# A change to a kernel

A Trainium2 kernel in raw Bass. Each change is traced through the code before it is run; then its result is given, and at the end why.

## The inputs

The reference program's inputs, by name, type and shape:

~~~text
x: float32 [1250, 512]
src: int32 [40000]
dst: int32 [40000]
L0_gnn_Wk: float32 [512, 256]
L0_gnn_bk: float32 [256]
L0_gnn_Wq: float32 [512, 256]
L0_gnn_bq: float32 [256]
L0_gnn_Wv: float32 [512, 256]
L0_gnn_bv: float32 [256]
L0_gnn_Wa: float32 [256, 512]
L0_gnn_ba: float32 [512]
L0_gnn_Wf: float32 [512, 512]
L0_gnn_bf: float32 [512]
L0_mix_Wq: float32 [512, 512]
L0_mix_bq: float32 [512]
L0_mix_Wk: float32 [512, 512]
L0_mix_bk: float32 [512]
L0_mix_Wv: float32 [512, 512]
L0_mix_bv: float32 [512]
L0_mix_Wo: float32 [512, 512]
L0_mix_bo: float32 [512]
L0_ffn_ln1_g: float32 [512]
L0_ffn_ln1_b: float32 [512]
L0_ffn_Wr: float32 [512, 64]
L0_ffn_codebook: float32 [64, 64]
L0_ffn_W1: float32 [64, 512, 256]
L0_ffn_b1: float32 [64, 256]
L0_ffn_W2: float32 [64, 256, 512]
L0_ffn_b2: float32 [64, 512]
L0_ffn_Ws1: float32 [512, 1024]
L0_ffn_bs1: float32 [1024]
L0_ffn_Ws2: float32 [1024, 512]
L0_ffn_bs2: float32 [512]
L0_ffn_ffln_g: float32 [512]
L0_ffn_ffln_b: float32 [512]
L0_ffn_Wf1: float32 [512, 256]
L0_ffn_bf1: float32 [256]
L0_ffn_Wf2: float32 [256, 512]
L0_ffn_bf2: float32 [512]
~~~

## The kernel

This version passes the check below. Parts that the changes do not touch are left out, as marked.

~~~python
from contextlib import ExitStack
import numpy as np
import concourse.bass as bass
from concourse import mybir
F32 = mybir.dt.float32
F32R = mybir.dt.float32r
BF16 = mybir.dt.bfloat16
F16 = mybir.dt.float16
I32 = mybir.dt.int32
U32 = mybir.dt.uint32
ALU = mybir.AluOpType
ACT = mybir.ActivationFunctionType
AX = mybir.AxisListType
N, D, P = 1250, 512, 125
T = N // P
KD = D // 128
# ... lines 17 to 20 left out
E, TOPK, DFF, DSH = 64, 2, 256, 1024
B = 128
RANKS = -(-N // B) * B
U = 4
# ... lines 25 to 27 left out
CHUNKS = [(0, 500), (500, 500), (1000, 250)]
# ... lines 29 to 32 left out
COLS = {}
for _name, _n in (("mbq", 4), ("gbq", 2), ("gbk", 2), ("ba", 4), ("bs1", 8), ("bf1", 2), ("g1", 4),
                  ("b1ln", 4), ("gf", 4), ("bfln", 4), ("eb1", 2 * E)):
    COLS[_name] = (sum(n for _, n in COLS.values()), _n)
NCOLS = sum(n for _, n in COLS.values())
ROWS = {"mbk": 0, "mbv": 1, "mbo": 2, "gbf": 3, "bs2": 4, "bf2": 5, "gbv": 6}
class Turns:
# ... lines 40 to 45 left out
    def bank(self, name, i):
        return self.place[name][i] % RING
    def filled(self, name, i):
        return self.place[name][i] + 1
    def read(self, g):
        return self.who[g], self.who[:g + 1].count(self.who[g])
    def group_read(self, name, i):
        return self.read(self.place[name][i])
TURNS = Turns([
# ... lines 55 to 57 left out
    ("mix_o", ["dve"] * 20),
    ("moT", ["act"] * 10),
    ("mix_wo", ["dve"] * 10),
    ("gnn_qk", ["act"] * 12),
# ... lines 62 to 76 stand in the diff
        eng.wait_ge(sem, value)
def block_kernel(nc, A, out):
    ctx = ExitStack()
    with ctx:
# ... lines 81 to 84 left out
        def sem(name):
            return ctx.enter_context(nc.semaphore(name))
# ... lines 87 to 92 left out
        ident = keep("ident", [128, 128], F32)
        cols = keep("cols", [128, NCOLS], F32)
        rows = keep("rows", [128, len(ROWS), D], F32)
        XR = keep("XR", [P, T, D], F32)
        st = keep("st", [P, T, 6], F32)
        mv = keep("mv", [P, T, 2], F32)
        mv2 = keep("mv2", [P, T, 2], F32)
        rs = keep("rs", [P, T], F32)
        eps = keep("eps", [P, 1], F32)
        Wr_s = keep("Wr_s", [128, KD, E], F32)
        cbT_s = keep("cbT_s", [E, E], F32)
        b2_s = keep("b2_s", [E, D], F32)
# ... lines 105 to 107 left out
        wtop = keep("wtop", [P, T, TOPK], F32)
# ... lines 109 to 164 left out
        tf = ph("tf", [P, 2, D], F32, 30)
        yz = ph("yz", [P, T, D], F32, 102)
        HM = ph("HM", [P, T, D], F32, 20)
        hT = ph("hT", [128, KD, N], F32, 60)
        Ws1_s = ph("Ws1_s", [128, KD, DSH], F32, 80)
        Ws2_s = ph("Ws2_s", [128, DSH // 128, D], F32, 0)
        hsT = ph("hsT", [128, 2, DSH // 128, 250], F32, 96)
        Wf1_s = ph("Wf1_s", [128, KD, DFF], F32, 16)
        Wf2_s = ph("Wf2_s", [128, 2, D], F32, 112)
# ... lines 174 to 180 left out
        combT = ph("combT", [E, N], F32, 54)
# ... lines 182 to 196 left out
        Yt = ph("Yt", [P, 2, TOPK, D], F32, 80)
        fz = ph("fz", [P, 2, D], F32, 88)
        fT = ph("fT", [128, KD, N], F32, 60)
        f1T = ph("f1T", [128, 2, N], F32, 96)
        outS = ph("outS", [P, 2, D], F32, 92)
        ps = ctx.enter_context(nc.psum_tensor("ps", [128, 8 * 512], F32))
        def bank(b, n, p=128, off=0):
            return ps[0:p, b * 512 + off:b * 512 + off + n]
# ... lines 205 to 217 left out
        ws1_in, ws2_in, wf1_in, wf2_in = sem("ws1_in"), sem("ws2_in"), sem("wf1_in"), sem("wf2_in")
        st_in = [sem(f"st_in{i}") for i in range(4)]
        w_in = [sem(f"w_in{u}") for u in range(U)]
        consts = sem("consts")
# ... lines 222 to 227 stand in the diff
        tk_made, ek_made, kf_made = sem("tk_made"), sem("ek_made"), sem("kf_made")
        kv_summed, kvb_made = sem("kv_summed"), sem("kvb_made")
        kv_used = sem("kv_used")
        split_made = sem("split_made")
# ... lines 232 to 244 left out
        y_made, z_made, z_out = sem("y_made"), sem("z_made"), sem("z_out")
# ... lines 246 to 253 left out
        yt_in = [sem(f"yt_in{i}") for i in range(2)]
        yt_used, fz_made = sem("yt_used"), sem("fz_made")
# ... lines 256 to 258 left out
        def col(name, i, n=1, p=128):
            o = COLS[name][0] + i
            return cols[0:p, o:o + n]
        def row(name, n=D):
            return rows[0:P, ROWS[name], 0:n]
        def in_range(group):
            return nc.s_assert_within(group, 0, EC // EG - 1, skip_runtime_bounds_check_because=
                                      "first group + count is at most the number of groups, as made on VectorE")
        @blk.sync
        def _(sp):
# ... lines 269 to 272 left out
            for j, w in enumerate(("mWqT", "mWkT", "mWvT")):
# ... lines 274 to 277 left out
            for j, w in enumerate(("gWq", "gWk", "gWv")):
# ... lines 279 to 281 left out
            sp.dma_start(b2_s[:, :], A["b2"]).then_inc(small_in, 16)
# ... lines 283 to 288 left out
            sp.wait_ge(filled, TURNS.filled("mix_o", 19))
            for j, w in enumerate(("src", "dst")):
# ... lines 291 to 303 left out
            sp.wait_ge(filled, TURNS.filled("gnn_f", 9))
            sp.dma_start(Ws2_s[:, :, :], A["Ws2"].rearrange("(k p) n -> p k n", p=128)).then_inc(ws2_in, 16)
            sp.dma_start(Wf1_s[:, :, :], A["Wf1"].rearrange("(p k) n -> p k n", k=KD)).then_inc(wf1_in, 16)
            sp.dma_start(Ws1_s[:, :, :], A["Ws1"].rearrange("(p k) n -> p k n", k=KD)).then_inc(ws1_in, 16)
# ... lines 308 to 319 left out
            sp.dma_start(Wf2_s[:, :, :], A["Wf2"].rearrange("(p k) n -> p k n", k=2)).then_inc(wf2_in, 16)
# ... lines 321 to 323 left out
            for t in range(T):
                if t >= 2:
                    sp.wait_ge(yt_used, t - 1)
                sp.dma_start(Yt[:, t % 2], y_v[t]).then_inc(yt_in[t % 2], 16)
# ... lines 328 to 334 left out
        def _(gp):
            nc.gpsimd.memset(ident[:, :], 0.0)
            nc.gpsimd.memset(eps[:, :], 1e-5)
# ... lines 338 to 340 left out
            nc.gpsimd.affine_select(out=ident[:, :], in_=ident[:, :], compare_op=ALU.not_equal, fill=1.0,
# ... lines 342 to 344 left out
            for t in range(T):
                gp.wait_ge(xn_made, t + 1)
                nc.gpsimd.tensor_tensor(XR[:, t, :], xs[:, t, :], xn[:, t, :], ALU.add)
            gp.drain()
            for t in range(T):
                nc.gpsimd.tensor_tensor(XR[:, t, :], XR[:, t, :], row("mbo"), ALU.add)
            gp.drain().then_inc(xr_made, 1)
            gp.wait_ge(act_read, TURNS.group_read("xnT", 8)[1])
            gp.wait_ge(dve_read, TURNS.group_read("xnT", 9)[1])
            nc.gpsimd.memset(vt[:, :, :, 128:129], 1.0)
            gp.drain().then_inc(consts, 1)
            gp.wait_ge(filled, TURNS.filled("mix_o", 19))
# ... lines 357 to 379 left out
            for b, (lo_b, n_b) in enumerate(at_range):
# ... lines 381 to 386 left out
            for i in range(4):
                gp.wait_ge(qk_out[i], 32)
            nc.gpsimd.memset(C[:, :, N:NQ], 0.0)
# ... lines 390 to 406 stand in the diff
            nc.gpsimd.memset(ones[:, :], 1.0)
            gp.drain()
            nc.gpsimd.tensor_copy(iotaE[:, :], iotaE_i[:, :])
            nc.gpsimd.affine_select(out=ltri[:, :], in_=ones[:, :], compare_op=ALU.is_gt, fill=0.0,
# ... lines 411 to 416 stand in the diff
                for t in range(T):
                    gp.indirect_dma_start(
                        out=list_d, out_offset=bass.IndirectOffsetOnAxis(ap=posi[:, k, t:t + 1], axis=0),
                        in_=toki[:, k, t:t + 1], in_offset=None).then_inc(list_made, 16)
            gp.wait_ge(list_made, 16 * TOPK * T)
            gp.wait_ge(dve_read, TURNS.group_read("rank", 2)[1])
# ... lines 423 to 426 left out
            def wait_alone(s, value, j=0):
                gp.wait_ge(s, value)
                nc.gpsimd.tensor_tensor(carry[:, j, :], eps[0:1, :], eps[0:1, :], ALU.add)
# ... lines 430 to 485 left out
        def _(v):
            V_ = nc.vector
            def reads(name, i):
                v.wait_ge(filled, TURNS.filled(name, i))
            def stats(src, mvt, tiles):
                for t in tiles:
                    V_.bn_stats(st[:, t, :], src[:, t, :])
                v.drain()
                for t in tiles:
                    V_.bn_aggr(mvt[:, t, :], st[:, t, :])
                v.drain().then_inc(ln_var, 1)
            def inverse_std(count):
                v.wait_ge(ln_std, count)
                V_.reciprocal(rs[:, :], rs[:, :])
                v.drain()
            def normalise(dst, src, mvt, t):
                return V_.tensor_scalar(dst, src, mvt[:, t, 0:1], rs[:, t:t + 1], ALU.subtract, ALU.mult)
# ... lines 503 to 507 left out
            for t in range(T):
                normalise(xn[:, t, :], xs[:, t, :], mv, t).then_inc(xn_made, 1)
            for t in range(1, T, 2):
                reads("xnT", t)
                V_.tensor_copy(xnT[:, :, t * P:t * P + P],
                               bank(TURNS.bank("xnT", t), 4 * P).rearrange("p (k n) -> p k n", k=4)).then_inc(dve_read, 1)
            for m in range(KD):
                for c, (o, n) in enumerate(CHUNKS):
                    i = 3 * m + c
                    v.wait_ge(feat_q, i + 1)
                    V_.scalar_tensor_tensor(qT[:, m, o:o + n], eq[:, i % 2, 0:n], 1.0, rq[:, i % 2, 0:n],
                                            ALU.min, ALU.add).then_inc(qT_made, 1)
# ... lines 520 to 522 left out
            for t in range(T):
                reads("mix_kv", 2 * t)
                V_.tensor_tensor(tk[:, t % 2, :], bank(TURNS.bank("mix_kv", 2 * t), D, P), row("mbk"), ALU.add).then_inc(dve_read, 1)
# ... lines 526 to 530 left out
                V_.tensor_tensor(vt[:, t % 2, :, 0:128], bank(TURNS.bank("mix_kv", 2 * t + 1), D, P).rearrange("p (k n) -> p k n", k=KD),
                                 row("mbv").rearrange("p (k n) -> p k n", k=KD), ALU.add).then_inc(dve_read, 1)
# ... lines 533 to 539 left out
            for p in range(KD):
                src = ps[:, (6 + p // 2) * 512 + (p % 2) * 129:(6 + p // 2) * 512 + (p % 2) * 129 + 129]
# ... lines 542 to 546 left out
            v.wait_ge(xr_made, 1)
            for t in range(T):
# ... lines 549 to 557 left out
                for i in range(2):
                    V_.tensor_tensor(mo[:, t, 256 * i:256 * i + 256].rearrange("p (k h d) -> p k h d", k=2, h=2),
                                     pairs[i][:, :, 0:128].rearrange("p k (h d) -> p k h d", h=2),
                                     zt[:, t % 2, 4 * i:4 * i + 4].rearrange("p (k h) -> p k h", k=2).unsqueeze(3).to_broadcast([P, 2, 2, 64]),
                                     ALU.mult).then_inc(dve_read, 1)
            for t in range(T):
                reads("mix_wo", t)
                V_.tensor_tensor(XR[:, t, :], bank(TURNS.bank("mix_wo", t), D, P), XR[:, t, :], ALU.add).then_inc(dve_read, 1)
# ... lines 566 to 570 left out
            for i in range(4):
                v.wait_ge(act_read, TURNS.group_read("gnn_qk", 3 * i + 2)[1])
# ... lines 573 to 579 left out
            for t in range(T):
                reads("gnn_v", t)
                V_.tensor_tensor(V[:, t, :, 0:3:2, :], bank(TURNS.bank("gnn_v", t), HEADS * DK, P).rearrange("p (h j d) -> p h j d", j=2, d=DK),
                                 row("gbv", HEADS * DK).rearrange("p (h j d) -> p h j d", j=2, d=DK), ALU.add).then_inc(dve_read, 1)
# ... lines 584 to 589 left out
            V_.tensor_tensor(ov[:, 2, :], ov[:, 0, :], ov[:, 1, :], ALU.mult)
            v.drain()
            V_.tensor_tensor(ov[:, 0, :], ov[:, 2, :], gi[:, 0, :], ALU.mult)
            V_.tensor_tensor(ov[:, 1, :], ov[:, 2, :], gi[:, 1, :], ALU.mult)
# ... lines 594 to 598 left out
            V_.tensor_scalar(lo, lo, -1.0, float(EC // EG), ALU.mult, ALU.add)
            v.drain()
            V_.tensor_scalar(lim[:, 4:5], hi, -1.0, None, ALU.add)
# ... lines 602 to 610 left out
            for b, (lo_b, n_b) in enumerate(at_range):
# ... lines 612 to 619 left out
            def keep_heads(i, step):
                if step == 0:
                    v.wait_ge(den_kept, i + 1)
                if step < 4:
                    a, o = step // 2, (step % 2) * (PIECE // 2)
                    V_.reciprocal(rden[:, a, o:o + PIECE // 2], rden[:, a, o:o + PIECE // 2])
# ... lines 626 to 631 left out
                V_.scalar_tensor_tensor(aggT[32 * (h % 4):32 * (h % 4) + 32, h // 4, o:o + HALF].rearrange("p (a n) -> p a n", a=2),
                                        sums_of(i, 96 * j, 32), 0.0, rden[32 * j + 32:32 * j + 64, :, :], ALU.max, ALU.mult)
                if step == 5:
                    v.drain().then_inc(head_kept, 1)
            for n in range(HEADS * 2 * T):
# ... lines 637 to 639 left out
                    v.wait_ge(att_used, n // 2 - 1)
                o = (i % 2) * HALF
                V_.tensor_tensor(att[:, n % 4, :, :], scores_of(n), C[:, s, o:o + HALF].rearrange("p (a n) -> p a n", a=2), ALU.mult).then_inc(att_made, 1)
                if n % 2 and i >= 1 and 1 <= s <= 6:
# ... lines 644 to 665 stand in the diff
                V_.tensor_scalar(prob[:, 5 * i:5 * i + 5, :], bank(TURNS.bank("logit", i), 5 * E, P).rearrange("p (t e) -> p t e", t=5),
                                 1 / 0.7, None, ALU.mult).then_inc(dve_read, 1)
            v.drain()
            V_.tensor_reduce(sm[:, 0, :], prob[:, :, :], axis=AX.X, op=ALU.max)
            v.drain()
            V_.tensor_scalar(sm[:, 0, :], sm[:, 0, :], -1.0, None, ALU.mult)
            v.drain().then_inc(lmax_made, 1)
            v.wait_ge(prob_exp, T)
            V_.reciprocal(sm[:, 1, :], sm[:, 1, :])
            v.drain()
            V_.tensor_tensor(prob[:, :, :], prob[:, :, :], sm[:, 1, :].unsqueeze(2).to_broadcast([P, T, E]), ALU.mult)
# ... lines 677 to 682 left out
            V_.tensor_tensor(sm[:, 2, :].unsqueeze(2), top8[:, :, 0:1], top8[:, :, 1:2], ALU.add)
            v.drain()
            V_.reciprocal(sm[:, 2, :], sm[:, 2, :])
# ... lines 686 to 688 left out
            V_.tensor_tensor(wtop[:, :, :], top8[:, :, 0:TOPK], sm[:, 2, :].unsqueeze(2).to_broadcast([P, T, TOPK]), ALU.mult)
# ... lines 690 to 693 left out
            V_.tensor_tensor(Mb[:, :, :], M1[:, :, :], M2[:, :, :], ALU.add)
            v.drain().then_inc(m_made, 1)
            V_.tensor_tensor(prob[:, :, :], M1[:, :, :], wtop[:, :, 0:1].to_broadcast([P, T, E]), ALU.mult)
            V_.tensor_tensor(tmpr[:, :, :], M2[:, :, :], wtop[:, :, 1:2].to_broadcast([P, T, E]), ALU.mult)
            v.drain()
            V_.tensor_tensor(prob[:, :, :], prob[:, :, :], tmpr[:, :, :], ALU.add)
            v.drain()
            V_.tensor_scalar(prob[:, :, :], prob[:, :, :], 4.0, None, ALU.mult)
            v.drain().then_inc(comb_made, 1)
            for i in range(2):
                reads("rank", i)
                V_.tensor_copy(rankS[:, 5 * i:5 * i + 5, :], bank(TURNS.bank("rank", i), 5 * E, P).rearrange("p (t e) -> p t e", t=5)).then_inc(dve_read, 1)
            reads("rank", 2)
            V_.tensor_reduce(sm[0:1, 5, 0:1], bank(TURNS.bank("rank", 2), E, 1), axis=AX.X, op=ALU.max).then_inc(dve_read, 1)
            v.drain()
            for k, M in ((0, M1), (1, M2)):
                V_.tensor_tensor(tmpr[:, :, :], M[:, :, :], rankS[:, :, :], ALU.mult)
                v.drain()
                V_.tensor_reduce(sm[:, 6 + k, :], tmpr[:, :, :], axis=AX.X, op=ALU.add)
                v.drain()
                V_.scalar_tensor_tensor(posf[:, k, :], sm[:, 6 + k, :], float(E), sm[:, 3 + k, :], ALU.mult, ALU.add)
# ... lines 715 to 717 left out
            V_.tensor_scalar(sm[0:1, 5, 1:2], sm[0:1, 5, 0:1], float(B - 1), None, ALU.add)
            v.drain()
            V_.tensor_copy(rounds[:, :], sm[0:1, 5, 1:2])
            v.drain()
            V_.tensor_single_scalar(rounds[:, :], rounds[:, :], B.bit_length() - 1, ALU.logical_shift_right)
            v.drain().then_inc(round_made, 1)
# ... lines 724 to 732 stand in the diff
                if not isinstance(r, int):
                    v.wait_ge(zg_in[U - 1], 16 * (GROUPS + 1) * r)
                V_.tensor_single_scalar(gat[:, :], lst[:, :], 1, ALU.logical_shift_right)
                v.drain().then_inc(gat_made, 1)
                def group(g, first):
                    for u in range(U):
# ... lines 739 to 741 left out
                        for k in range(KD):
                            i = V_.tensor_scalar(hgT[:, u % 2, k, :], bank(u % 2, B, 128, k * B), col("g1", k), col("b1ln", k), ALU.mult, ALU.add)
                        i.then_inc(tr_read, 1)
                group(0, True)
                with v.Fori(1, GROUPS) as g:
                    group(g, False)
            v.wait_ge(cols_in, 16)
            one_round(0)
# ... lines 750 to 777 stand in the diff
            def reads(name, i):
                a.wait_ge(filled, TURNS.filled(name, i))
            def std(mvt, count):
                a.wait_ge(ln_var, count)
                S_.activation(rs[:, :].unsqueeze(2), mvt[:, :, 1:2], ACT.Sqrt, bias=eps[:, :]).then_inc(ln_std, 1)
            std(mv, 1)
            for t in range(0, T, 2):
                reads("xnT", t)
                S_.copy(xnT[:, :, t * P:t * P + P], bank(TURNS.bank("xnT", t), 4 * P).rearrange("p (k n) -> p k n", k=4)).then_inc(act_read, 1)
            a.wait_ge(cols_in, 16)
            for m in range(KD):
                for c, (o, n) in enumerate(CHUNKS):
                    i = 3 * m + c
                    reads("mix_q", i)
# ... lines 792 to 794 left out
                    S_.activation(eq[:, i % 2, 0:n], b, ACT.Exp, bias=col("mbq", m))
                    S_.activation(rq[:, i % 2, 0:n], b, ACT.Relu, bias=col("mbq", m)).then_inc(act_read, 1)
                    a.drain().then_inc(feat_q, 1)
            a.wait_ge(qT_made, 12)
            for t in range(T):
# ... lines 800 to 802 left out
                S_.activation(ek[:, t % 2, :], tk[:, t % 2, :], ACT.Exp).then_inc(ek_made, 1)
            for t in range(T):
                reads("moT", t)
                S_.copy(moT[:, :, t * P:t * P + P], bank(TURNS.bank("moT", t), 4 * P).rearrange("p (k n) -> p k n", k=4)).then_inc(act_read, 1)
            for i in range(4):
                for c, (o, n) in enumerate(CHUNKS):
                    reads("gnn_qk", 3 * i + c)
                    if i >= 2 and c == 0:
                        a.wait_ge(split_made, i - 1)
                    S_.activation(fqk[:, i % 2, o:o + n], bank(TURNS.bank("gnn_qk", 3 * i + c), n), ACT.Identity,
                                  bias=col("gbq" if i < 2 else "gbk", i % 2)).then_inc(act_read, 1)
            a.wait_ge(filled, TURNS.filled("gnn_v", 9))
            a.wait_ge(range_made, 1)
            at_range = [a.value_load(ranges[b:b + 1, 1:2], min_val=1, max_val=EC // EG) for b in range(T)]
            def keep_counts(b):
                a.wait_ge(c_sum, b + 1)
                S_.copy(C[:, b, 0:N], ps[0:P, (b % 2) * 1536:(b % 2) * 1536 + N]).then_inc(c_kept, 1)
            for b, n_b in enumerate(at_range):
                if b == 0:
                    a.drain().then_inc(dA_used[0], 1)
                with a.Fori(0, n_b) as g:
                    a.drain()
                    a.wait_ge(dA_made[b], g + 1)
                    S_.activation(sqA[:, :, :], dA[:, :, :], ACT.Square).then_inc(dA_used[b], 1)
                    a.drain()
                    for j in range(EG):
                        a.wait_ge(oh_used[b], g * EG + j + 1)
                        S_.activation(ohA[:, j, :], sqA[:, j, :], ACT.Relu, bias=1.0, scale=-1.0).then_inc(ohA_made[b], 1)
# ... lines 831 to 835 left out
            def keep_den(i):
# ... lines 837 to 839 left out
                S_.activation(rden[:, :, :], sums_of(i, 0, 128), ACT.Identity, bias=tiny[:, :]).then_inc(den_kept, 1)
            for n in range(HEADS * 2 * T):
# ... lines 842 to 844 left out
                S_.activation(b, b, ACT.Exp, scale=float(DK) ** -0.5).then_inc(s_exp, 1)
                if s == 1 and n % 2 == 0 and i >= 1:
                    keep_den(i - 1)
            keep_den(HEADS - 1)
            for m in range(KD):
                for c, (o, n) in enumerate(CHUNKS):
# ... lines 851 to 859 stand in the diff
                                      bias=col("b1ln", k), scale=col("g1", k))
                i.then_inc(act_read, 1)
            for c, (o, n) in enumerate(CHUNKS):
                reads("rT", c)
                S_.copy(rTs[:, o:o + n], bank(TURNS.bank("rT", c), n, E)).then_inc(act_read, 1)
# ... lines 865 to 882 stand in the diff
                n = E * r + U * g + u
                a.wait_ge(h_done, n + 1)
                at_least(a, e_done, n - 1)
                for m in range(2):
                    i = S_.activation(ehT[:, u % 2, m, :], bank(2 + u % 2, B, 128, m * B), ACT.Silu,
                                      bias=cols[:, bass.ds(COLS["eb1"][0] + m + 2 * (U * g + u), 1)])
                i.then_inc(h_read, 1)
            def result(r, g, u):
# ... lines 891 to 893 left out
                S_.copy(eo[:, u, :], bank(4 + u % 2, D)).then_inc(e_read, 1)
            def one_round(r):
                def group(g, first):
                    for u in range(U):
                        hidden(r, g, u)
# ... lines 899 to 905 left out
                    group(g, False)
                result(r, GROUPS - 1, U - 1)
            one_round(0)
# ... lines 909 to 926 stand in the diff
            def turn(name, i):
                g = TURNS.place[name][i]
                if g >= RING:
                    who, count = TURNS.read(g - RING)
                    pe.wait_ge(act_read if who == "act" else dve_read, count)
                return TURNS.bank(name, i)
            def read_by_now(name, i):
                who, count = TURNS.group_read(name, i)
                pe.wait_ge(act_read if who == "act" else dve_read, count)
            pe.wait_ge(consts, 1)
            for t in range(T):
                pe.wait_ge(xn_made, t + 1)
                b = turn("xnT", t)
                for k in range(KD):
                    i = nc.tensor.transpose(bank(b, P, 128, k * P), xn[:, t, k:D:KD], ident[0:P, 0:P])
                i.then_inc(filled, 1)
            read_by_now("xnT", 8)
            read_by_now("xnT", 9)
            pe.wait_ge(mw_in, 48)
            for m in range(KD):
                for c, (o, n) in enumerate(CHUNKS):
                    b = turn("mix_q", 3 * m + c)
                    for k in range(KD):
                        i = MM(bank(b, n), mW[:, 0, k, m * 128:m * 128 + 128], xnT[:, k, o:o + n], start=k == 0, stop=k == KD - 1)
                    i.then_inc(filled, 1)
            def sum_kv(t):
                pe.wait_ge(kf_made, t + 1)
                read_by_now("mix_kv", 2 * t + 1)
                for p in range(KD):
                    i = MM(bank(6 + p // 2, 129, 128, (p % 2) * 129), kf[:, t % 2, p * 128:p * 128 + 128], vt[:, t % 2, p, :],
                           start=t == 0 and p % 2 == 0, stop=t == T - 1 and p % 2 == 1, skip_group_check=True)
                i.then_inc(kv_used, 1)
            for t in range(T):
                for w in range(2):
                    b = turn("mix_kv", 2 * t + w)
                    for k in range(KD):
                        i = MM(bank(b, D, P), xnT[:, k, t * P:t * P + P], mW[:, 1 + w, k, :], start=k == 0, stop=k == KD - 1)
                    i.then_inc(filled, 1)
# ... lines 965 to 970 left out
            for t in range(T):
                for i in range(2):
                    b = turn("mix_o", 2 * t + i)
                    for j in range(2):
                        k = MM(bank(b, 130, P, 130 * j), qT[:, 2 * i + j, t * P:t * P + P], kvb[:, 2 * i + j, :], start=True, stop=True)
                    k.then_inc(filled, 1)
            for t in range(T):
                read_by_now("mix_o", 2 * t + 1)
                b = turn("moT", t)
                for k in range(KD):
                    i = nc.tensor.transpose(bank(b, P, 128, k * P), mo[:, t, k * 128:k * 128 + 128], ident[0:P, 0:P])
                i.then_inc(filled, 1)
            pe.wait_ge(mwo_in, 16)
            for t in range(T):
                read_by_now("moT", t)
                b = turn("mix_wo", t)
                for k in range(KD):
                    i = MM(bank(b, D, P), moT[:, k, t * P:t * P + P], mWo[:, k, :], start=k == 0, stop=k == KD - 1)
                i.then_inc(filled, 1)
            pe.wait_ge(gw_in, 48)
            for i in range(4):
                for c, (o, n) in enumerate(CHUNKS):
                    b = turn("gnn_qk", 3 * i + c)
                    for k in range(KD):
                        j = MM(bank(b, n), gW[:, i // 2, k, (i % 2) * 128:(i % 2) * 128 + 128], xnT[:, k, o:o + n], start=k == 0, stop=k == KD - 1)
                    j.then_inc(filled, 1)
            for t in range(T):
                b = turn("gnn_v", t)
                for k in range(KD):
                    i = MM(bank(b, HEADS * DK, P), xnT[:, k, t * P:t * P + P], gW[:, 2, k, :], start=k == 0, stop=k == KD - 1)
                i.then_inc(filled, 1)
            for i in range(RING):
                read_by_now("gnn_v", 9 - i)
            pe.wait_ge(range_made, 1)
            at_range = [pe.value_load(ranges[b:b + 1, 1:2], min_val=1, max_val=EC // EG) for b in range(T)]
            for b, n_b in enumerate(at_range):
                if b >= 2:
                    pe.wait_ge(c_kept, b - 1)
                for o, n in BANKED:
                    i = MM(ps[0:P, (b % 2) * 1536 + o:(b % 2) * 1536 + o + n], zeros[0:1, 0:P], zeros[0:1, 0:n],
                           start=True, stop=False, skip_group_check=True)
                i.then_inc(oh_used[b], EG)
                with pe.Fori(0, n_b) as g:
                    for j in range(EG):
                        pe.wait_ge(oh_made[b], g * EG + j + 1)
                        pe.wait_ge(ohA_made[b], g * EG + j + 1)
                        for o, n in BANKED:
                            i = MM(ps[0:P, (b % 2) * 1536 + o:(b % 2) * 1536 + o + n], ohA[:, j, :], ohB[:, j, o:o + n],
# ... lines 1019 to 1021 left out
            def scores(n):
# ... lines 1023 to 1028 left out
                for a in range(2):
                    o = (i % 2) * HALF + a * PIECE
                    j = MM(scores_of(n)[:, a, :], Kst[:, h % 4, s * P:s * P + P], Qst[:, h % 4, o:o + PIECE], start=True, stop=True)
# ... lines 1032 to 1034 left out
            def sums(m):
# ... lines 1036 to 1039 left out
                for a in range(2):
                    for j in range(2):
                        h = 2 * (i // 2) + j
                        k = MM(sums_of(i, 64 * j, 64)[:, a, :], V[:, s, h // 2, j:j + 2, :], att[:, (2 * m + j) % 4, a, :],
# ... lines 1044 to 1058 left out
            for m in range(KD):
                for c, (o, n) in enumerate(CHUNKS):
                    b = turn("gnn_a", 3 * m + c)
                    for k in range(2):
                        i = MM(bank(b, n), Wa_s[:, k, m:D:KD], aggT[:, k, o:o + n], start=k == 0, stop=k == 1)
                    i.then_inc(filled, 1)
            read_by_now("gnn_a", 11)
            for t in range(T):
                b = turn("gnn_f", t)
                for k in range(KD):
                    i = MM(bank(b, D, P), h1T[:, k, t * P:t * P + P], Wf_s[:, k, :], start=k == 0, stop=k == KD - 1)
                i.then_inc(filled, 1)
            for t in range(T):
                pe.wait_ge(z_made, t + 1)
                b = turn("hT", t)
# ... lines 1074 to 1079 stand in the diff
                b = turn("rT", c)
                for k in range(KD):
                    i = MM(bank(b, n, E), Wr_s[:, k, :], hT[:, k, o:o + n], start=k == 0, stop=k == KD - 1)
                i.then_inc(filled, 1)
            read_by_now("rT", 2)
            for c in range(2):
                b = turn("logit", c)
# ... lines 1087 to 1092 stand in the diff
                for t in (range(5 * c, 5 * c + 5) if c < 2 else (T,)):
                    o = (t - 5 * c) * E
                    for q in range(min(t + 1, T)):
                        i = MM(bank(b, E, P, o), (ltri if q == t else ones)[:, :], Mb[:, q, :], start=q == 0, stop=q == min(t, T - 1))
                i.then_inc(filled, 1)
            pe.wait_ge(comb_made, 1)
            for c, (t0, n) in enumerate(((0, 4), (4, 4), (8, 2))):
                b = turn("combT", c)
# ... lines 1101 to 1129 stand in the diff
            R = pe.value_load(rounds[0:1, 0:1], min_val=1, max_val=RANKS // B)
            def transposes(r, g, u):
                n = E * r + U * g + u
                pe.wait_ge(zg_in[u], 16 * ((GROUPS + 1) * r + g + 1))
                at_least(pe, tr_read, n - 1)
                for k in range(KD):
                    i = nc.tensor.transpose(bank(u % 2, B, 128, k * B), Zg[:, u, k:D:KD], ident[:, :])
                i.then_inc(tr_done, 1)
            def hidden(r, g, u):
# ... lines 1139 to 1142 left out
                for m in range(2):
                    for k in range(KD):
                        i = MM(bank(2 + u % 2, B, 128, m * B), W1[u][:, k, m:DFF:2], hgT[:, u % 2, k, :], start=k == 0, stop=k == KD - 1)
                i.then_inc(h_done, 1)
            def result(r, g, u):
# ... lines 1148 to 1150 left out
                for m in range(2):
                    i = MM(bank(4 + u % 2, D), ehT[:, u % 2, m, :], W2[u][:, m, :], start=m == 0, stop=m == 1)
                i.then_inc(e_done, 1)
            def one_round(r):
                def group(g, first):
                    for u in range(U):
                        transposes(r, g, u)
                        if u:
                            hidden(r, g, u - 1)
# ... lines 1160 to 1163 left out
                        elif not first:
                            hidden(r, g - 1, U - 1)
# ... lines 1166 to 1169 left out
                hidden(r, GROUPS - 1, U - 1)
                result(r, GROUPS - 1, U - 2)
                result(r, GROUPS - 1, U - 1)
            one_round(0)
            with pe.If(R > 1):
                with pe.Fori(1, R) as r:
                    one_round(r)
# ... lines 1177 to 1207 stand in the diff
    g = {k: np.asarray(a) for k, a in inputs.items()}
    def pk(a, k):
        return a.reshape(128, k)
    def kp(a):
# ... lines 1212 to 1219 left out
    arrays = {
        "x": g["x"], "cols": cols, "rows": rows,
        "src": g["src"].reshape(EC, P).T, "dst": g["dst"].reshape(EC, P).T,
# ... lines 1223 to 1234 left out
~~~

## The check

Each version is built for the chip and then run in the instruction-level simulator with its race detector on. The run must end, and the outputs must be finite and agree with the reference within bounds. A version can fail by a data race, a semaphore race, a deadlock, NaN or inf, wrong values, a read of memory that it has not written, or a refusal by the build. The simulator fills memory that was never written with NaN and refuses most reads of bytes that still belong to an earlier tile.

## Change 1, to the kernel above

~~~diff
--- before.py
+++ after.py
@@ -62,15 +62,20 @@
     ("gnn_v", ["dve"] * 10),
     ("gnn_a", ["act"] * 12),
     ("gnn_f", ["dve"] * 10),
-    ("hT", ["act"] * 10),
+    ("hT", ["act", "dve"] * 5),
     ("rT", ["act"] * 3),
     ("logit", ["dve"] * 2),
+    ("hidden", ["act"] * 8),
     ("rank", ["dve"] * 3),
     ("combT", ["act"] * 3),
-    ("shared", (["act"] * 4) + (["act"] * 4 + ["dve"] * 2) * 4 + ["dve"] * 2),
-    ("fT", ["act"] * 10),
-    ("f1", ["act"] * 6),
-    ("f2", ["dve"] * 10),
+    ("shared", ["dve"] * 2), ("hidden", ["act"] * 4),
+    ("shared", ["dve"] * 2), ("hidden", ["act"] * 4),
+    ("shared", ["dve"] * 2), ("hidden", ["act"] * 4),
+    ("shared", ["dve"] * 4),
+    ("fT", ["act", "dve"] * 2), ("f1", ["act"] * 2),
+    ("fT", ["act", "dve"] * 2), ("f2", ["dve"] * 4), ("f1", ["act"] * 2),
+    ("fT", ["act", "dve"]), ("f2", ["dve"] * 4), ("f1", ["act"] * 2),
+    ("f2", ["dve"] * 2),
 ])
 def at_least(eng, sem, value):
     if not isinstance(value, int) or value > 0:
@@ -222,6 +227,9 @@
         filled = sem("filled")
         act_read, dve_read = sem("act_read"), sem("dve_read")
         ln_var, ln_std = sem("ln_var"), sem("ln_std")
+        y_var, y_std, z_var, z_std, f_var, f_std = (sem("y_var"), sem("y_std"), sem("z_var"), sem("z_std"),
+                                                    sem("f_var"), sem("f_std"))
+        xy_kept = sem("xy_kept")
         xn_made, xr_made = sem("xn_made"), sem("xr_made")
         feat_q = sem("feat_q")
         qT_made = sem("qT_made")
@@ -390,17 +398,16 @@
             nc.gpsimd.memset(Qst[:, :, N:NQ].bitcast(F32), 0.0)
             gp.drain().then_inc(pads_made, 1)
             z_v = z_d.rearrange("(t p) d -> t p d", p=P)
-            gp.wait_ge(filled, TURNS.filled("gnn_f", 9))
             for t in range(T):
                 gp.wait_ge(y_made, t + 1)
-                nc.gpsimd.tensor_tensor(XR[:, t, :], XR[:, t, :], yz[:, t, :], ALU.add)
-            gp.drain().then_inc(xr_made, 1)
+                nc.gpsimd.tensor_tensor(XR[:, t, :], XR[:, t, :], yz[:, t, :], ALU.add).then_inc(xy_kept, 1)
             for t in range(T):
                 gp.wait_ge(z_made, t + 1)
                 gp.dma_start(z_v[t], yz[:, t, :]).then_inc(z_out, 16)
             nc.gpsimd.iota(iotaE_i[:, :], pattern=[[1, E]], base=0, channel_multiplier=0)
             gp.wait_ge(z_out, 16 * T)
-            gp.wait_ge(act_read, TURNS.group_read("hT", 9)[1])
+            gp.wait_ge(act_read, TURNS.group_read("hT", 8)[1])
+            gp.wait_ge(dve_read, TURNS.group_read("hT", 9)[1])
             nc.gpsimd.iota(toki[:, :, :], pattern=[[1, TOPK], [TOPK * P, T]], base=0, channel_multiplier=TOPK)
             nc.gpsimd.memset(nobody[:, :], NOBODY)
             nc.gpsimd.memset(lst[:, :], NOBODY)
@@ -411,6 +418,9 @@
                                     base=0, pattern=[[1, P]], channel_multiplier=-1)
             gp.drain().then_inc(consts, 1)
             gp.dma_start(list_d.rearrange("(p n) o -> p (n o)", p=128), nobody[:, :]).then_inc(list_clear, 16)
+            gp.wait_ge(xy_kept, T)
+            for t in range(T):
+                nc.gpsimd.tensor_tensor(XR[:, t, :], XR[:, t, :], row("bf2"), ALU.add).then_inc(xy_kept, 1)
             gp.wait_ge(list_clear, 16)
             gp.wait_ge(pos_made, 1)
             for k in range(TOPK):
@@ -644,22 +654,37 @@
                     keep_heads(i - 1, s - 1)
             for step in range(6):
                 keep_heads(HEADS - 1, step)
-            for t in range(T):
-                reads("gnn_f", t)
-                V_.tensor_tensor(tf[:, t % 2, :], bank(TURNS.bank("gnn_f", t), D, P), row("gbf"), ALU.add).then_inc(dve_read, 1)
+            def spread(src, mvt, t, made):
+                V_.bn_stats(st[:, t, :], src)
                 v.drain()
-                V_.scalar_tensor_tensor(XR[:, t, :], tf[:, t % 2, :], 0.0, XR[:, t, :], ALU.max, ALU.add)
-            v.drain()
-            stats(XR, mv, range(T))
-            inverse_std(2)
-            for t in range(T):
-                normalise(yz[:, t, :], XR[:, t, :], mv, t).then_inc(y_made, 1)
-            v.drain()
-            stats(yz, mv2, range(T))
-            inverse_std(3)
-            v.wait_ge(xr_made, 2)
-            for t in range(T):
-                normalise(yz[:, t, :], yz[:, t, :], mv2, t).then_inc(z_made, 1)
+                V_.bn_aggr(mvt[:, t, :], st[:, t, :])
+                v.drain().then_inc(made, 1)
+            def norm_tile(dst, src, mvt, t, std):
+                v.wait_ge(std, t + 1)
+                V_.reciprocal(rs[:, t:t + 1], rs[:, t:t + 1])
+                v.drain()
+                return normalise(dst, src, mvt, t)
+            for t in range(T + 2):
+                if t < T:
+                    reads("gnn_f", t)
+                    V_.tensor_tensor(tf[:, t % 2, :], bank(TURNS.bank("gnn_f", t), D, P), row("gbf"), ALU.add).then_inc(dve_read, 1)
+                    v.drain()
+                    V_.scalar_tensor_tensor(XR[:, t, :], tf[:, t % 2, :], 0.0, XR[:, t, :], ALU.max, ALU.add)
+                    v.drain()
+                    spread(XR[:, t, :], mv, t, y_var)
+                if 1 <= t <= T:
+                    norm_tile(yz[:, t - 1, :], XR[:, t - 1, :], mv, t - 1, y_std).then_inc(y_made, 1)
+                    v.drain()
+                    spread(yz[:, t - 1, :], mv2, t - 1, z_var)
+                if t >= 2:
+                    v.wait_ge(xy_kept, t - 1)
+                    norm_tile(yz[:, t - 2, :], yz[:, t - 2, :], mv2, t - 2, z_std).then_inc(z_made, 1)
+            for t in range(1, T, 2):
+                reads("hT", t)
+                for k in range(KD):
+                    i = V_.tensor_scalar(hT[:, k, t * P:t * P + P], bank(TURNS.bank("hT", t), P, 128, k * P),
+                                         col("g1", k), col("b1ln", k), ALU.mult, ALU.add)
+                i.then_inc(dve_read, 1)
             V_.tensor_scalar(row("bs2"), row("bs2"), 0.25, None, ALU.mult)
             for i in range(2):
                 reads("logit", i)
@@ -724,9 +749,8 @@
             for c in range(5):
                 for k in range(2):
                     t = 2 * c + k
-                    g = shared_out(c, k)
-                    reads("shared", g)
-                    V_.scalar_tensor_tensor(HM[:, t, :], bank(TURNS.bank("shared", g), D, P), 0.25, row("bs2"), ALU.mult, ALU.add).then_inc(dve_read, 1)
+                    reads("shared", t)
+                    V_.scalar_tensor_tensor(HM[:, t, :], bank(TURNS.bank("shared", t), D, P), 0.25, row("bs2"), ALU.mult, ALU.add).then_inc(dve_read, 1)
             R = v.value_load(rounds[0:1, 0:1], min_val=1, max_val=RANKS // B)
             def one_round(r):
                 v.wait_ge(lst_in, 16 * (r + 1))
@@ -750,28 +774,39 @@
             with v.If(R > 1):
                 with v.Fori(1, R) as r:
                     one_round(r)
-            for t in range(T):
-                v.wait_ge(yt_in[t % 2], 16 * (t // 2 + 1))
-                V_.scalar_tensor_tensor(HM[:, t, :], Yt[:, t % 2, 0, :], wtop[:, t, 0:1], HM[:, t, :], ALU.mult, ALU.add)
-                v.drain()
-                V_.scalar_tensor_tensor(HM[:, t, :], Yt[:, t % 2, 1, :], wtop[:, t, 1:2], HM[:, t, :], ALU.mult, ALU.add)
-                v.drain().then_inc(yt_used, 1)
-            stats(HM, mv, range(T))
-            inverse_std(4)
-            for t in range(T):
-                if t >= 2:
-                    v.wait_ge(filled, TURNS.filled("fT", t - 2))
-                normalise(fz[:, t % 2, :], HM[:, t, :], mv, t).then_inc(fz_made, 1)
-                V_.tensor_tensor(XR[:, t, :], XR[:, t, :], row("bf2"), ALU.add)
-                v.drain()
-                V_.tensor_tensor(XR[:, t, :], XR[:, t, :], HM[:, t, :], ALU.add)
-            v.drain()
-            for t in range(T):
+            def f_read(t):
+                reads("fT", t)
+                for k in range(KD):
+                    i = V_.tensor_scalar(fT[:, k, t * P:t * P + P], bank(TURNS.bank("fT", t), P, 128, k * P),
+                                         col("gf", k), col("bfln", k), ALU.mult, ALU.add)
+                i.then_inc(dve_read, 1)
+            def output(t):
                 reads("f2", t)
                 if t >= 2:
                     v.wait_ge(out_sent[t % 2], 16 * (t // 2))
                 V_.tensor_tensor(outS[:, t % 2, :], bank(TURNS.bank("f2", t), D, P), XR[:, t, :], ALU.add).then_inc(dve_read, 1)
                 v.drain().then_inc(out_made, 1)
+            v.wait_ge(xy_kept, 2 * T)
+            for t in range(T + 3):
+                if t < T:
+                    v.wait_ge(yt_in[t % 2], 16 * (t // 2 + 1))
+                    V_.scalar_tensor_tensor(HM[:, t, :], Yt[:, t % 2, 0, :], wtop[:, t, 0:1], HM[:, t, :], ALU.mult, ALU.add)
+                    v.drain()
+                    V_.scalar_tensor_tensor(HM[:, t, :], Yt[:, t % 2, 1, :], wtop[:, t, 1:2], HM[:, t, :], ALU.mult, ALU.add)
+                    v.drain().then_inc(yt_used, 1)
+                    spread(HM[:, t, :], mv, t, f_var)
+                if 1 <= t <= T:
+                    if t >= 3:
+                        v.wait_ge(filled, TURNS.filled("fT", t - 3))
+                    norm_tile(fz[:, (t - 1) % 2, :], HM[:, t - 1, :], mv, t - 1, f_std).then_inc(fz_made, 1)
+                    V_.tensor_tensor(XR[:, t - 1, :], XR[:, t - 1, :], HM[:, t - 1, :], ALU.add)
+                if t >= 3 and t % 2:
+                    f_read(t - 2)
+                if t == T:
+                    for i in range(4):
+                        output(i)
+            for i in range(4, T):
+                output(i)
         @blk.scalar
         def _(a):
             S_ = nc.scalar
@@ -851,9 +886,16 @@
                     i = 3 * m + c
                     reads("gnn_a", i)
                     S_.activation(h1T[:, m, o:o + n], bank(TURNS.bank("gnn_a", i), n), ACT.Relu, bias=col("ba", m)).then_inc(act_read, 1)
-            std(mv, 2)
-            std(mv2, 3)
-            for t in range(T):
+            def std_tile(mvt, t, var, done):
+                a.wait_ge(var, t + 1)
+                S_.activation(rs[:, t:t + 1], mvt[:, t, 1:2], ACT.Sqrt, bias=eps[:, :]).then_inc(done, 1)
+            for t in range(T + 1):
+                if t < T:
+                    std_tile(mv, t, y_var, y_std)
+                if t:
+                    a.wait_ge(y_made, t)
+                    std_tile(mv2, t - 1, z_var, z_std)
+            for t in range(0, T, 2):
                 reads("hT", t)
                 for k in range(KD):
                     i = S_.activation(hT[:, k, t * P:t * P + P], bank(TURNS.bank("hT", t), P, 128, k * P), ACT.Identity,
@@ -865,18 +907,20 @@
             a.wait_ge(lmax_made, 1)
             for t in range(T):
                 S_.activation(prob[:, t, :], prob[:, t, :], ACT.Exp, bias=sm[:, 0, t:t + 1], accum_out=sm[:, 1, t:t + 1]).then_inc(prob_exp, 1)
+            def shared_hidden(c):
+                for i in range(4):
+                    reads("hidden", 4 * c + i)
+                    for k in range(2):
+                        j = S_.activation(hsT[:, c % 2, 2 * i + k, :], bank(TURNS.bank("hidden", 4 * c + i), 250, 128, 250 * k), ACT.Silu, bias=col("bs1", 2 * i + k))
+                    j.then_inc(act_read, 1)
+            shared_hidden(0)
+            shared_hidden(1)
             for c, tiles in enumerate(((0, 4), (4, 4), (8, 2))):
                 reads("combT", c)
                 S_.copy(combT[:, tiles[0] * P:(tiles[0] + tiles[1]) * P], bank(TURNS.bank("combT", c), tiles[1] * P, E)).then_inc(act_read, 1)
-            for c in range(5):
-                if c >= 2:
-                    a.wait_ge(filled, TURNS.filled("shared", shared_out(c - 2, 1)))
-                for i in range(4):
-                    g = shared_hid(c, i)
-                    reads("shared", g)
-                    for k in range(2):
-                        j = S_.activation(hsT[:, c % 2, 2 * i + k, :], bank(TURNS.bank("shared", g), 250, 128, 250 * k), ACT.Silu, bias=col("bs1", 2 * i + k))
-                    j.then_inc(act_read, 1)
+            for c in range(2, 5):
+                a.wait_ge(filled, TURNS.filled("shared", 2 * c - 3))
+                shared_hidden(c)
             a.wait_ge(round_made, 1)
             R = a.value_load(rounds[0:1, 0:1], min_val=1, max_val=RANKS // B)
             def hidden(r, g, u):
@@ -909,18 +953,27 @@
             with a.If(R > 1):
                 with a.Fori(1, R) as r:
                     one_round(r)
-            std(mv, 4)
-            for t in range(T):
+            def f_read(t):
                 reads("fT", t)
                 for k in range(KD):
                     i = S_.activation(fT[:, k, t * P:t * P + P], bank(TURNS.bank("fT", t), P, 128, k * P), ACT.Identity,
                                       bias=col("bfln", k), scale=col("gf", k))
                 i.then_inc(act_read, 1)
-            for c, (o, n) in enumerate(CHUNKS):
+            def f1_read(c):
+                o, n = CHUNKS[c]
                 for m in range(2):
                     i = 2 * c + m
                     reads("f1", i)
                     S_.activation(f1T[:, m, o:o + n], bank(TURNS.bank("f1", i), n), ACT.Silu, bias=col("bf1", m)).then_inc(act_read, 1)
+            for t in range(T):
+                std_tile(mv, t, f_var, f_std)
+                if t >= 2 and t % 2 == 0:
+                    f_read(t - 2)
+                if t == 6:
+                    f1_read(0)
+            f_read(8)
+            f1_read(1)
+            f1_read(2)
         @blk.tensor
         def _(pe):
             MM = nc.tensor.matmul
@@ -1074,6 +1127,7 @@
                 for k in range(KD):
                     i = nc.tensor.transpose(bank(b, P, 128, k * P), yz[:, t, k:D:KD], ident[0:P, 0:P])
                 i.then_inc(filled, 1)
+            read_by_now("hT", 8)
             read_by_now("hT", 9)
             pe.wait_ge(small_in, 48)
             for c, (o, n) in enumerate(CHUNKS):
@@ -1087,6 +1141,26 @@
                 for t in range(5):
                     i = MM(bank(b, E, P, t * E), rTs[:, (5 * c + t) * P:(5 * c + t + 1) * P], cbT_s[:, :], start=True, stop=True)
                 i.then_inc(filled, 1)
+            pe.wait_ge(ws1_in, 16)
+            pe.wait_ge(ws2_in, 16)
+            def shared_hidden(c):
+                for g in range(4):
+                    b = turn("hidden", 4 * c + g)
+                    for k2 in range(2):
+                        for k in range(KD):
+                            i = MM(bank(b, 250, 128, 250 * k2), Ws1_s[:, k, (2 * g + k2) * 128:(2 * g + k2 + 1) * 128],
+                                   hT[:, k, c * 250:c * 250 + 250], start=k == 0, stop=k == KD - 1)
+                    i.then_inc(filled, 1)
+            def shared_rows(c):
+                read_by_now("hidden", 4 * c + 3)
+                for t in (2 * c, 2 * c + 1):
+                    b = turn("shared", t)
+                    MM(bank(b, D, P), combT[:, t * P:t * P + P], b2_s[:, :], start=True, stop=False)
+                    for k in range(DSH // 128):
+                        i = MM(bank(b, D, P), hsT[:, c % 2, k, (t % 2) * P:(t % 2) * P + P], Ws2_s[:, k, :], start=False, stop=k == DSH // 128 - 1)
+                    i.then_inc(filled, 1)
+            shared_hidden(0)
+            shared_hidden(1)
             pe.wait_ge(m_made, 1)
             for c in range(3):
                 b = turn("rank", c)
@@ -1101,29 +1175,11 @@
                 for t in range(n):
                     i = nc.tensor.transpose(bank(b, P, E, t * P), prob[:, t0 + t, :], ident[0:P, 0:P])
                 i.then_inc(filled, 1)
-            pe.wait_ge(ws1_in, 16)
-            pe.wait_ge(ws2_in, 16)
-            def shared_rows(c):
-                read_by_now("shared", shared_hid(c, 3))
-                if c == 0:
-                    read_by_now("combT", 2)
-                for k2 in range(2):
-                    t = 2 * c + k2
-                    b = turn("shared", shared_out(c, k2))
-                    MM(bank(b, D, P), combT[:, t * P:t * P + P], b2_s[:, :], start=True, stop=False)
-                    for k in range(DSH // 128):
-                        i = MM(bank(b, D, P), hsT[:, c % 2, k, k2 * P:k2 * P + P], Ws2_s[:, k, :], start=False, stop=k == DSH // 128 - 1)
-                    i.then_inc(filled, 1)
-            for c in range(5):
-                for g in range(4):
-                    b = turn("shared", shared_hid(c, g))
-                    for k2 in range(2):
-                        for k in range(KD):
-                            i = MM(bank(b, 250, 128, 250 * k2), Ws1_s[:, k, (2 * g + k2) * 128:(2 * g + k2 + 1) * 128],
-                                   hT[:, k, c * 250:c * 250 + 250], start=k == 0, stop=k == KD - 1)
-                    i.then_inc(filled, 1)
-                if c:
-                    shared_rows(c - 1)
+            read_by_now("combT", 2)
+            for c in range(3):
+                shared_rows(c)
+                shared_hidden(c + 2)
+            shared_rows(3)
             shared_rows(4)
             for i in range(RING):
                 read_by_now("shared", len(TURNS.place["shared"]) - 1 - i)
@@ -1177,31 +1233,41 @@
             pe.wait_ge(tr_read, R * E)
             pe.wait_ge(h_read, R * E)
             pe.wait_ge(e_read, R * E)
-            for t in range(T):
-                pe.wait_ge(fz_made, t + 1)
-                b = turn("fT", t)
-                for k in range(KD):
-                    i = nc.tensor.transpose(bank(b, P, 128, k * P), fz[:, t % 2, k:D:KD], ident[0:P, 0:P])
-                i.then_inc(filled, 1)
-            pe.wait_ge(wf1_in, 16)
-            pe.wait_ge(wf2_in, 16)
-            for c, (o, n) in enumerate(CHUNKS):
-                read_by_now("fT", min(T - 1, (o + n) // P - 1))
+            def f_transposed(tiles):
+                for t in tiles:
+                    pe.wait_ge(fz_made, t + 1)
+                    b = turn("fT", t)
+                    for k in range(KD):
+                        i = nc.tensor.transpose(bank(b, P, 128, k * P), fz[:, t % 2, k:D:KD], ident[0:P, 0:P])
+                    i.then_inc(filled, 1)
+            def f1(c):
+                o, n = CHUNKS[c]
+                last = (o + n) // P - 1
+                read_by_now("fT", last)
+                read_by_now("fT", last - 1)
                 for m in range(2):
                     b = turn("f1", 2 * c + m)
                     for k in range(KD):
                         i = MM(bank(b, n), Wf1_s[:, k, m:DFF:2], fT[:, k, o:o + n], start=k == 0, stop=k == KD - 1)
                     i.then_inc(filled, 1)
-            for t in range(T):
-                read_by_now("f1", 2 * min(2, t // 4) + 1)
-                b = turn("f2", t)
-                for k in range(2):
-                    i = MM(bank(b, D, P), f1T[:, k, t * P:t * P + P], Wf2_s[:, k, :], start=k == 0, stop=k == 1)
-                i.then_inc(filled, 1)
-def shared_hid(c, i):
-    return i if c == 0 else 4 + 6 * (c - 1) + i
-def shared_out(c, k):
-    return 4 + 6 * c + 4 + k if c < 4 else 4 + 6 * 4 + k
+            def f2(tiles):
+                for t in tiles:
+                    read_by_now("f1", 2 * min(2, t // 4) + 1)
+                    b = turn("f2", t)
+                    for k in range(2):
+                        i = MM(bank(b, D, P), f1T[:, k, t * P:t * P + P], Wf2_s[:, k, :], start=k == 0, stop=k == 1)
+                    i.then_inc(filled, 1)
+            pe.wait_ge(wf1_in, 16)
+            pe.wait_ge(wf2_in, 16)
+            f_transposed(range(0, 4))
+            f1(0)
+            f_transposed(range(4, 8))
+            f2(range(0, 4))
+            f1(1)
+            f_transposed(range(8, T))
+            f2(range(4, 8))
+            f1(2)
+            f2(range(8, T))
 def kernel(**inputs):
     import concourse.bacc as bacc
     from concourse.bass_utils import run_bass_kernel_spmd
~~~

### Trace

1. The diff in order.
 - TURNS: `hT` alternates act/dve. A new `hidden` group is split from `shared`. `fT`, `f1` and `f2` are interleaved.
 - New semaphores: `y_var`, `y_std`, `z_var`, `z_std`, `f_var`, `f_std`, `xy_kept`.
 - GpSimd: the `gnn_f` wait is dropped, the XR add counts `xy_kept`, and a `bf2` add is added.
 - VectorE: y/z normalisation per tile (`tf`, `XR`, `yz`, `rs`, `mv`, `mv2`), odd `hT` tiles, simpler `shared` indices, f phase per tile, odd `fT`, `output`.
 - ScalarE: `std_tile`, even `hT`, `shared_hidden` before `combT`, f phase mixing `f_read` and `f1_read`.
 - TensorE: one more `hT` wait, hidden chunks 0 and 1 before rank, f phase reordered.

2. Per-tile y/z pipeline: can the engines block each other? VectorE at t=0 gives y_var 1. At t=1 it gives y_var 2, waits y_std 1, then gives y_made 1 and z_var 1. At t=2 it gives y_var 3, waits y_std 2, then xy_kept 1 and z_std 1. ScalarE runs y0, y1, z0, y2, z1, each fed by an increment that comes before VectorE's matching wait. At t=11 VectorE waits xy_kept 10 and z_std 10; GpSimd gives ten before any z DMA. No cycle.

3. Is `rs[:, t]` overwritten too early? The mv2 root for tile t-1 follows `a.wait_ge(y_made, t)`, and y_made is raised by the normalise that reads rs. `yz` in place waits `xy_kept, t - 1` for tile t-2, exactly the GpSimd reads up to that tile. Both close.

4. VectorE now reads `col("g1", k)` before its own `v.wait_ge(cols_in, 16)`. ScalarE passed `a.wait_ge(cols_in, 16)` before `feat_q`, on which VectorE waited. The columns are there.

5. Counts up to the experts. `TURNS.read` counts readers in list order, so each engine must read in that order. The list gives ScalarE five even hT, three rT, eight hidden, three combT, then four hidden three times; its code does the same. VectorE: five odd hT, two logit, three rank, ten shared; the same. ScalarE's slot wait for c=2 is filled("shared", 1), for c=4 filled("shared", 5); both name the last reader of that hsT slot. This part agrees.

6. Does the earlier hsT write meet yz? hsT holds 2·8·250·4 = 16000 bytes from 96 KiB, that is 98304..114304. yz starts at 104448. Slot 0 entries 6 and 7 (104304..106304) overlap yz tile 0. TensorE's yz reads end before filled hT 9. The z DMA also reads yz, and `z_out` is awaited in the printed code only by GpSimd. The old order put hsT behind `comb_made` and `m_made`, whose chain has left-out lines. In the new order ScalarE reaches hsT after lmax_made and the hidden fill; the printed route (z_made, hT, rT, logit, small_in, ws1_in, ws2_in) has no z_out. A probable race, resting on a few left-out queue lines such as those on sync.

7. The f phase on VectorE. List: fT1, fT3, fT5, fT7, f2 0..3, fT9, f2 4..9. Code: f_read(1) at t=3, 3 at t=5, 5 at t=7, 7 at t=9, outputs 0..3 at t=10, f_read(9) at t=11, then outputs 4..9. They agree.

8. The f phase on ScalarE, counted from the last act read before it. The list gives fT0=1, fT2=2, f1_0=3, f1_1=4, fT4=5, fT6=6, f1_2=7, f1_3=8, fT8=9, f1_4=10, f1_5=11. The code runs `if t >= 2 and t % 2 == 0: f_read(t - 2)` and then `if t == 6: f1_read(0)`. So t=2 reads fT0 (1), t=4 fT2 (2), t=6 fT4 (3), f1_0 (4), f1_1 (5), t=8 fT6 (6). Then come f_read(8) (7), f1_2 (8), f1_3 (9), f1_4 (10), f1_5 (11). The orders differ.

9. First consumer: f2(0..3) waits `read_by_now("f1", 1)`, count 4, which is f1_0 in truth, while f1_1 is the fifth. Does anything else order f1_1? TensorE has already waited fz_made 8 for fT7. VectorE raises that after f_std 8, which ScalarE raises at t=7, after f1_read(0) at t=6. The Trainium skill's PSUM page describes the ScalarE queue as strict FIFO, and this std follows f1_1 in it. This place closes by that route, not by the count.

10. Middle consumer: f1(1) needs fT4..fT7. `read_by_now("fT", 6)` is count 6, and the sixth read is indeed fT6; dve count 4 is fT7. That is sound. f1(2) needs fT8 under count 9, where fT8 was seventh. Sound too.

11. Second f2 block: tile 4 waits `read_by_now("f1", 2 * min(2, 1) + 1)`, f1_3, count 8. The eighth increment is f1_2, which writes f1T[:, 0, 500:1000]. f1_3 writes f1T[:, 1, 500:1000] and gives the ninth. The f2 matmul for tile 4 with k=1 reads f1T[:, 1, 500:625]. Could a side route order it, as in step 9? TensorE's last fz_made wait is 10, behind f_std 10 at t=9, before f_read(8) and so before f1_3. With list positions from fT0=0, f2_4 is 18; for a ring of six, turn waits on position 12, f2_2, a dve read of an older result. VectorE itself waits on nothing from ScalarE after f_std 10. No route remains.

12. The PSUM side has the same gap: f1_3 is position 15, and the next user of its bank is 21, f2_7, whose turn waits act count 8 again. For that bank ScalarE's read may still be pending while TensorE writes; the Trainium skill's PSUM page treats such an overlap on one bank and quadrant as a collision. Tile 8 waits count 11, f1_5, and is right.

13. Does the order mismatch hang instead? f1(1) needs act 6, available after t=8, and VectorE outputs 0..3 at t=10 need of TensorE only f2 0..3. TensorE's act 8 arrives. The run proceeds.

14. Weighing. The count fault in step 11 is visible wholly in printed lines and leaves a write and a read of f1T unordered on every schedule. The hsT/yz overlap of step 6, earlier in the run, would be of the same class. No deadlock or space problem was found; values may even come out right by timing, yet the race detector would see unordered accesses. The forecast is a data race.

Verdict before the run: it fails with a data race (chance of passing: 4 in 100).

### Result

The version failed with a data race.

~~~text
RaceCondition: Single-core race (core 0)
WRITE(hsT_129) without proper synchronization with prior op READ(yz_124) that updates z_out to 16, but this WRITE only waited on z_out >= 0. The prior op is SDMA packets on SWDGE queue 0 (qPoolDynamic) engines 0,1,2,3,4,5,6,7,8,9,10,11,12,13,14,15 (#8 on engine 0).
Prior Instruction I-933 :  PL DMACopy wait:S[z_made]>=1 out=[dt.float32@z_d_set:[[512, 125], [1, 512]]] in=[dt.float32@yz_124_set:[[5120, 125], [1, 512]]] queue=qPoolDynamic mode=Copy oob_is_err=True cce_op=AluOpType.bypass single_packet=False ant_dge_precooked=False  update:S[z_out]+=16
Current Instruction I-5170 : ACT Activation wait:S[filled]>=145 out=[dt.float32@hsT_129_set+1500:[[4000, 128], [1, 250]]] in=[dt.float32@ps_set:[[4096, 128], [1, 250]], dt.float32@cols_50_set+18:[[166, 128], [1, 1]], 1, 0] func=ActivationFunctionType.Silu 
~~~

## Trying a fix

Step 6 found this fault: I-933, the z DMA, reads yz_124 from 104448, and I-5170, ScalarE's hsT_129 write at +1500, entry 6, waits only filled 145. ScalarE needs z_out at 160. Steps 8, 11 and 12's misordered act reads are mended too, by matching ScalarE to TURNS.

~~~diff
--- before.py
+++ after.py
@@ -914,4 +914,5 @@
                         j = S_.activation(hsT[:, c % 2, 2 * i + k, :], bank(TURNS.bank("hidden", 4 * c + i), 250, 128, 250 * k), ACT.Silu, bias=col("bs1", 2 * i + k))
                     j.then_inc(act_read, 1)
+            a.wait_ge(z_out, 16 * T)
             shared_hidden(0)
             shared_hidden(1)
@@ -968,10 +969,10 @@
             for t in range(T):
                 std_tile(mv, t, f_var, f_std)
+                if t == 6:
+                    f1_read(0)
                 if t >= 2 and t % 2 == 0:
                     f_read(t - 2)
-                if t == 6:
-                    f1_read(0)
+            f1_read(1)
             f_read(8)
-            f1_read(1)
             f1_read(2)
         @blk.tensor
~~~

The full z_out count proves all ten yz reads finished before either hsT slot is written, and GpSimd issues those DMAs without needing this ScalarE work. ScalarE's last eleven reads now follow TURNS, so count 8 means f1_3. TensorE fills f1_2 and f1_3 before fT8, so the swap closes no cycle. The remaining risk is another tensor at a left-out address that the earlier hsT or the per-tile final phase now meets. Chance of passing: 80 in 100.

The patched version passed the check.

The run confirms both hunks together; neither was tested alone, and nothing was run on a chip. The patch cures the fault and keeps the change's order on TensorE. It gives up overlap of the first hidden activations with the z DMAs. hsT touches only yz tiles 0 to 4, but ten DMAs share `z_out`, so no smaller count would name them. No other printed place needs mending.

## Why change 1 failed

The deciding rule comes from the Trainium skill's DMA page: only the full completion count shows that a DMA has finished, and with ten DMAs on one semaphore only the total covers them all.

In the passing kernel the hsT writes followed the combT fills, hence `m_made` and `comb_made`. Those likely lie behind GpSimd's `consts`, raised after `gp.wait_ge(z_out, 16 * T)`; the linking lines are left out. A chip is exposed too: the DMA could send hsT values to `z_d`. Damage was not run.

The trace in hindsight. The forecast of a data race was right. It rested mainly on a fault that the message does not report: the f1T read under act count 8 was ranked as certain. The reported pair was found with its bytes, but called only "A probable race", leaning on left-out queue lines. The message settles that doubt: no `z_out` wait orders it.

The counts of steps 8 and 11 stand. Step 11 assumed "a ring of six"; RING is not printed, so step 14 goes too far in calling the count fault "visible wholly in printed lines". The failing run stopped earlier, so the f1T race and step 12's bank overlap were never reported by a run. The patched version has neither: `f1_read(0)` before `f_read(4)` and `f1_read(1)` before `f_read(8)` restore the list's order.

To carry over. When a consumer is moved ahead of stages it used to follow, list every buffer sharing bytes with its output and check that the new route still comes after every earlier access of those bytes; for DMAs, a wait for their full count on that route shows it. Where waits come from a reader-order table, replay each engine's reads against it.
